# A change to a kernel

A Trainium2 kernel in raw Bass for eight cores. Each change is traced through the code before it is run; then its result is given, and at the end why.

## The inputs

From the reference program:

~~~python
kernel_name = 'mk_seq_postln_d1_jaxref_1024_0634b2'
def setup_inputs(seed: int = 0):
    np.random.seed(seed)
    _w = jnp.asarray
    def _L0_attn_setup():
        import jax, jax.numpy as jnp
        import numpy as np
        B, S, E, H, D = (2, 2048, 1024, 16, 64)
        key = jax.random.key(seed)
        ks = jax.random.split(key, 9)
        sc = 0.02
        return {'x': jax.random.normal(ks[0], (B, S, E), dtype=jnp.float32), 'Wq': jax.random.normal(ks[1], (H, E, D), dtype=jnp.float32) * sc, 'bq': jax.random.normal(ks[2], (H, D), dtype=jnp.float32) * sc, 'Wk': jax.random.normal(ks[3], (H, E, D), dtype=jnp.float32) * sc, 'bk': jax.random.normal(ks[4], (H, D), dtype=jnp.float32) * sc, 'Wv': jax.random.normal(ks[5], (H, E, D), dtype=jnp.float32) * sc, 'bv': jax.random.normal(ks[6], (H, D), dtype=jnp.float32) * sc, 'Wo': jax.random.normal(ks[7], (E, E), dtype=jnp.float32) * sc, 'bo': jax.random.normal(ks[8], (E,), dtype=jnp.float32) * sc}
    _L0_attn_in = _L0_attn_setup()
    def _L0_ffn_setup():
        import jax, jax.numpy as jnp
        import numpy as np
        DIM = 1024
        HIDDEN = 3072
        SCALE = 1.0 / 127.0
        def _dequant(w_int, dtype):
            return w_int.astype(dtype) * jnp.asarray(SCALE, dtype)
        key = jax.random.key(seed)
        k_x, k_g, k_u, k_d = jax.random.split(key, 4)
        x = jax.random.normal(k_x, (4, 2048, DIM), dtype=jnp.float32)
        w_gate = jax.random.randint(k_g, (HIDDEN, DIM), -127, 128, dtype=jnp.int32)
        w_up = jax.random.randint(k_u, (HIDDEN, DIM), -127, 128, dtype=jnp.int32)
        w_down = jax.random.randint(k_d, (DIM, HIDDEN), -127, 128, dtype=jnp.int32)
        return {'x': x, 'w_gate': w_gate, 'w_up': w_up, 'w_down': w_down}
    _L0_ffn_in = _L0_ffn_setup()
    _d = {
        "L0_attn_x": _L0_attn_in["x"],
        "L0_attn_Wq": _L0_attn_in["Wq"],
        "L0_attn_bq": _L0_attn_in["bq"],
        "L0_attn_Wk": _L0_attn_in["Wk"],
        "L0_attn_bk": _L0_attn_in["bk"],
        "L0_attn_Wv": _L0_attn_in["Wv"],
        "L0_attn_bv": _L0_attn_in["bv"],
        "L0_attn_Wo": _L0_attn_in["Wo"],
        "L0_attn_bo": _L0_attn_in["bo"],
        "L0_ffn_w_gate": _L0_ffn_in["w_gate"],
        "L0_ffn_w_up": _L0_ffn_in["w_up"],
        "L0_ffn_w_down": _L0_ffn_in["w_down"],
    }
    _x0 = _d["L0_attn_x"]
    _d["L0_attn_x"] = jax.random.normal(jax.random.fold_in(jax.random.key(seed), 1), (4, 4096, 1024), dtype=_x0.dtype)
    del _x0
    return _d
~~~

## The kernel

This version passes the check below. Parts that the changes do not touch are left out, as marked.

~~~python
import numpy as np
import ml_dtypes
from contextlib import ExitStack
import concourse.bass as bass
import concourse.mybir as mybir
from concourse.bass_utils import run_bass_kernel_spmd
F32 = mybir.dt.float32
BF16 = mybir.dt.bfloat16
I32 = mybir.dt.int32
AF = mybir.ActivationFunctionType
ALU = mybir.AluOpType
SEQ, EMB, NHEAD, DHEAD, HID = 4096, 1024, 16, 64, 3072
NPAIR, NEC, NHC = 8, 8, 24
NQ = 2048
NTC = SEQ // 128
# ... lines 16 to 58 stand in the diff
        self._attention()
        self._network()
    def _first_units(self):
        for i in range(8):
            self._unit('K', 0, i)
            self._unit('V', 0, 2 * i)
            self._unit('V', 0, 2 * i + 1)
            if i % 2:
                self._unit('Q', 0, i // 2)
            if 1 <= i <= 4:
# ... lines 69 to 150 stand in the diff
        def v(g, first, last):
            return [('V', g, i) for i in range(first, last)]
        def rows(qts):
            out = []
            for qt in qts:
                out += [('W', qt, 0), ('W', qt, 1)]
                if qt:
                    out.append(('T', qt - 1))
# ... lines 159 to 174 stand in the diff
            self.pe.append(('G', w))
# ... lines 176 to 196 stand in the diff
            if half:
                self._waves(*range(48, 96))
            for qt in range(8 * half, 8 * half + 8):
                self._unit('Y', qt, 0)
                if qt % 8:
                    self.dve.append(('N', 16 + qt - 1))
                self._unit('Y', qt, 1)
                self.act.append(('R', 16 + qt))
            self.dve.append(('N', 16 + qt))
    def _new(self, *unit):
        self.unit_no[unit] = len(self.units)
        self.units.append(unit)
# ... lines 209 to 215 stand in the diff
def build():
    nc = bass.Bass("TRN2", target_bir_lowering=False)
    es = ExitStack()
    d = {}
    for name, shape, dt in [
        ('x', (8, 128, NEC, 512), F32), ('xq', (NQ, EMB), F32),
        ('wq', (NPAIR, 128, NEC, 128), F32), ('wk', (NPAIR, 128, NEC, 128), F32),
        ('wv', (4, 128, NEC, 256), F32), ('wo', (128, NPAIR, EMB), F32),
        ('bq', (128, NPAIR), F32), ('bk', (128, NPAIR), F32),
# ... lines 225 to 232 stand in the diff
    es.enter_context(nc.sbuf_tensor('arena', [128, 207 * KB], mybir.dt.uint8))
    def place(name, kb, shape, dt):
        return nc.alloc_sbuf_tensor_at(name, list(shape), dt, offset=SBUF0 + int(kb * KB))
    o_allT = place('o_allT', 0, [128, NPAIR, NQ], BF16)
    x1T = place('x1T', 0, [128, NEC, NQ], BF16)
    xT = place('xT', 32, [128, NEC, SEQ], BF16)
    x1 = place('x1', 32, [128, 16, EMB], BF16)
# ... lines 240 to 268 stand in the diff
    st = place('st', 206.78125, [128, 2, 2, 6], F32)
    mv = place('mv', 206.875, [128, 2, 2], F32)
    ln_sb = place('ln_sb', 206.90625, [128, 2, 1], F32)
# ... lines 272 to 279 stand in the diff
        return (hc + 8) % NHC
    plan = Plan()
    ntile = len(plan.tiles)
    def sem(name):
# ... lines 284 to 290 stand in the diff
    sem_wv = [sem(f'sem_wv{i}') for i in range(2)]
    sem_wo = sem('sem_wo')
    sem_wgu = [sem(f'sem_wgu{i}') for i in range(4)]
    sem_wd = sem('sem_wd')
    sem_xq = [sem(f'sem_xq{i}') for i in range(2)]
    sem_unit = sem('sem_unit')
    sem_ev = sem('sem_ev')
    sem_s = sem('sem_s')
# ... lines 299 to 308 stand in the diff
    sem_ln = sem('sem_ln')
    sem_rs = sem('sem_rs')
    sem_n = sem('sem_n')
    sem_g = sem('sem_g')
    sem_u = sem('sem_u')
# ... lines 314 to 321 stand in the diff
            for name, dst in consts:
                sp.dma_start(dst[:], d[name]).then_inc(sem_const, 16)
            sp.wait_ge(sem_xin[7], 16)
            sp.dma_start(bo_sb[:], d['bo']).then_inc(sem_bo, 16)
            for qt in range(16):
                if qt < 2:
                    sp.wait_ge(sem_unit, plan.done('V', 3, 15))
                else:
                    sp.wait_ge(sem_ev, plan.done('W', qt - 2, 1))
                sp.dma_start(xq_sb[:, qt % 2], d['xq'][qt * 128:(qt + 1) * 128]).then_inc(
# ... lines 332 to 338 left out
        def _(pool):
            def load_qk(p):
                if p >= 2:
                    pool.wait_ge(sem_unit, plan.done('K', p - 2, 7))
                    pool.wait_ge(sem_unit, plan.done('Q', p - 2, 3))
                pool.dma_start(wk_sb[:, p % 2], d['wk'][p]).then_inc(sem_wk[p % 2], 16)
                pool.dma_start(wq_sb[:, p % 2], d['wq'][p]).then_inc(sem_wq[p % 2], 16)
            def load_v(g):
                if g >= 2:
                    pool.wait_ge(sem_unit, plan.done('V', g - 2, 15))
                pool.dma_start(wv_sb[:, g % 2], d['wv'][g]).then_inc(sem_wv[g % 2], 16)
            def load_x(b):
                pool.dma_start(xT[:, :, b * 512:(b + 1) * 512], d['x'][b]).then_inc(sem_xin[b], 16)
            def add_bias(qt):
                pool.wait_ge(sem_xq[qt % 2], 16 * (qt // 2 + 1))
                pool.tensor_add(xq_sb[:, qt % 2], xq_sb[:, qt % 2], bo_sb[:]).then_inc(sem_xqb, 1)
            def load_gu(i):
                if i >= 4:
                    pool.wait_ge(sem_u, plan.waves.index((i - 4, 1)) + 1)
# ... lines 358 to 367 stand in the diff
            pool.dma_start(wq_sb[:, 0], d['wq'][0]).then_inc(sem_wq[0], 16)
            for b in range(2, 8):
                load_x(b)
            load_qk(1)
            load_v(2)
            load_qk(2)
            load_qk(3)
# ... lines 375 to 381 stand in the diff
            add_bias(1)
            pool.wait_ge(sem_unit, plan.done('K', 7, 7))
            pool.wait_ge(sem_unit, plan.done('Q', 7, 3))
            for i in range(4):
                load_gu(i)
            for qt in range(2, 9):
                add_bias(qt)
            for i in range(4, 8):
                add_bias(i + 5)
                load_gu(i)
            for qt in range(13, 16):
# ... lines 393 to 399 stand in the diff
                               d['wd'][:, 4 * c:4 * c + 4]).then_inc(sem_wd, 16)
                load_gu(10 + c)
            for i in range(16, 2 * NHC):
# ... lines 403 to 442 stand in the diff
                out = ps[:].bitcast(BF16).rearrange("p (e k) -> p e k", k=128)
                for ec in range(NEC):
                    inst = pe.transpose(out[:, ec, :], x1[:, qt, ec * 128:(ec + 1) * 128], ident[:])
                return inst
            def down(unit, ps):
                _, qt, half = unit
                if qt % 8 == 0 and half == 0:
                    pe.wait_ge(sem_h, 48 * (qt // 8 + 1))
                    pe.wait_ge(sem_wd, 16 * 6)
                for hc in range(NHC):
                    inst = pe.matmul(ps[:], hT[:, hslot(hc), (qt % 8) * 128:(qt % 8 + 1) * 128],
                                     wd_sb[:, hc, half * 512:(half + 1) * 512],
# ... lines 455 to 461 stand in the diff
                if g >= 2:
                    pe.wait_ge(sem_exp, g - 1)
                for kc, c0, n in pieces:
                    for h in range(2):
                        r = slice(64 * h, 64 * h + 64)
                        inst = pe.matmul(ps_s[g % 2][:, h, c0:c0 + n],
                                         K2T[r, p % 2, kc * 128:(kc + 1) * 128],
# ... lines 469 to 511 stand in the diff
                bank, hc = ps_s[w % 2], i % NHC
                q1 = (i // NHC) * 1024 + half * 512
                if w < 2:
                    pe.wait_ge(sem_exp, ntile - 1 + w)
                if half == 0:
                    pe.wait_ge(sem_wgu[i % 4], 32 * (i // 4 + 1))
                if hc == 0:
                    pe.wait_ge(sem_ev, plan.done('T', q1 // 128 + 3))
                if w >= 2:
                    pe.wait_ge(sem_silu, w - 1)
                for ec in range(NEC):
                    inst = pe.matmul(bank[:, 0, :], wgb[:, i % 4, ec, :], x1T[:, ec, q1:q1 + 512],
                                     start=(ec == 0), stop=(ec == NEC - 1))
                inst.then_inc(sem_g, 1)
                if w >= 2:
                    pe.wait_ge(sem_h, w - 1)
                for ec in range(NEC):
                    inst = pe.matmul(bank[:, 1, :], wub[:, i % 4, ec, :], x1T[:, ec, q1:q1 + 512],
# ... lines 530 to 569 stand in the diff
                    act.activation(ln_sb[:, no % 2], mv[:, no % 2, 1:2], AF.Ln,
                                   bias=eps_sb[:]).then_inc(sem_ln, 1)
                    act.wait_ge(sem_ln, no + 1)
                    act.activation(rs[:, no % 2], ln_sb[:, no % 2], AF.Exp,
                                   scale=-0.5).then_inc(sem_rs, 1)
                else:
# ... lines 576 to 578 left out
                    act.activation(gs[:, no % 2], ps_s[no % 2][:, 0, :], AF.Silu,
                                   scale=1.0 / 127.0).then_inc(sem_silu, 1)
        @block.vector
        def _(dve):
            def project(unit, ps):
                kind, a, i = unit
                if kind == 'K':
                    dve.tensor_scalar(K2T[:, a % 2, i * 512:(i + 1) * 512], ps[:],
                                      bk_sb[:, a:a + 1], None, ALU.add).then_inc(sem_ev, 1)
                elif kind == 'Q':
# ... lines 589 to 615 stand in the diff
                    dve.wait_ge(sem_bn, 2 * norm + 2)
                    dve.bn_aggr(mv[:, norm % 2, :], st[:, norm % 2]).then_inc(sem_mv, 1)
            def rows_out(unit, ps, no):
                _, qt, half = unit
                cols = slice(half * 512, (half + 1) * 512)
                if half == 0:
                    dve.wait_ge(sem_xqb, qt + 1)
                    if qt >= 2:
                        dve.wait_ge(sem_n, qt - 1)
                dve.tensor_add(y1[:, qt % 2, cols], ps[:], xq_sb[:, qt % 2, cols]).then_inc(sem_ev, 1)
                dve.wait_ge(sem_ev, no + 1)
                statistics(y1[:, qt % 2, cols], half, qt)
            def down(unit, ps, no):
                _, qt, half = unit
                cols = slice(half * 512, (half + 1) * 512)
                if half == 0 and qt >= NY2:
                    dve.wait_ge(sem_y[qt % NY2], 16 * (qt // NY2))
                dve.scalar_tensor_tensor(y2[:, qt % NY2, cols], ps[:], FS2, x1[:, qt, cols],
                                         ALU.mult, ALU.add).then_inc(sem_ev, 1)
                dve.wait_ge(sem_ev, no + 1)
                statistics(y2[:, qt % NY2, cols], half, 16 + qt)
            dve.wait_ge(sem_const, 16 * len(consts))
            for what, no in plan.dve:
                if what == 'E':
                    unit, ps = plan.units[no], ps_u[no % 2]
                    dve.wait_ge(sem_unit, no + 1)
                    if unit[0] == 'W':
                        rows_out(unit, ps, no)
                    elif unit[0] == 'T':
                        qt = unit[1]
# ... lines 646 to 651 stand in the diff
                        project(unit, ps)
# ... lines 653 to 671 stand in the diff
                    if no < 16:
                        src, dst = y1[:, no % 2], x1[:, no]
                    else:
                        src = dst = y2[:, (no - 16) % NY2]
                    dve.tensor_scalar(dst, src, mv[:, no % 2, 0:1], rs[:, no % 2],
                                      ALU.subtract, ALU.mult).then_inc(sem_n, 1)
                else:
# ... lines 679 to 682 left out
                    if no == 48:
                        dve.wait_ge(sem_unit, plan.done('Y', 7, 1))
                    dve.tensor_mul(hT[:, hslot(i % NHC), q0:q0 + 512], ps_s[no % 2][:, 1, :],
                                   gs[:, no % 2]).then_inc(sem_h, 1)
    es.close()
    return nc
def _prep_shared(inp):
    bf = ml_dtypes.bfloat16
    Wq = np.asarray(inp['L0_attn_Wq'], np.float32)
    Wk = np.asarray(inp['L0_attn_Wk'], np.float32)
    Wv = np.asarray(inp['L0_attn_Wv'], np.float32)
    Wo = np.asarray(inp['L0_attn_Wo'], np.float32)
    bq = np.asarray(inp['L0_attn_bq'], np.float32)
    bk = np.asarray(inp['L0_attn_bk'], np.float32)
    bv = np.asarray(inp['L0_attn_bv'], np.float32)
# ... lines 698 to 701 left out
    def qk_tiles(W):
        fm = np.ascontiguousarray(np.transpose(W, (1, 0, 2)).reshape(EMB, EMB))
        out = np.empty((NPAIR, 128, NEC, 128), np.float32)
        for p in range(NPAIR):
            blk = fm[:, 128 * p:128 * (p + 1)]
            out[p] = blk.reshape(NEC, 128, 128).transpose(1, 0, 2)
        return np.ascontiguousarray(out)
    sh = {}
    sh['wq'] = qk_tiles(Wq)
    sh['wk'] = qk_tiles(Wk)
    vfm = np.transpose(Wv, (1, 0, 2)).reshape(EMB, EMB)
    v1 = vfm.reshape(NEC, 128, EMB).transpose(1, 0, 2)
    sh['wv'] = np.ascontiguousarray(
        v1.reshape(128, NEC, 4, 256).transpose(2, 0, 1, 3))
    sh['wo'] = np.ascontiguousarray(Wo.reshape(NPAIR, 128, EMB).transpose(1, 0, 2))
    sh['bq'] = np.ascontiguousarray(bq.reshape(NPAIR, 128).T)
    sh['bk'] = np.ascontiguousarray(bk.reshape(NPAIR, 128).T)
    sh['bo'] = np.ascontiguousarray(np.broadcast_to(bo.reshape(1, EMB), (128, EMB)))
    sh['bv'] = np.ascontiguousarray(np.broadcast_to(bv.reshape(1, EMB), (128, EMB)))
    sh['wg'] = np.ascontiguousarray(
        wg.reshape(NHC, 128, NEC, 128).transpose(0, 3, 2, 1))
# ... lines 723 to 733 stand in the diff
    return np.concatenate([np.arange(128 * c + 64 * r, 128 * c + 64 * r + 64) for c in range(NTC)])
def _key_order(r):
    own = np.arange(64 * r, 64 * r + 64)
# ... lines 737 to 743 stand in the diff
    sh = _prep_shared(inp)
    in_maps = []
    for c in range(8):
        s, r = c // 2, c % 2
        order = np.concatenate([128 * k + _key_order(r) for k in range(NTC)])
        m = dict(sh)
        m['x'] = np.ascontiguousarray(
            x[s][order].reshape(8, 512, NEC, 128).transpose(0, 3, 2, 1))
        m['xq'] = np.ascontiguousarray(x[s][own_rows(r)])
        m['mk'] = _mask(r)
        in_maps.append(m)
    nc = build()
    res = run_bass_kernel_spmd(nc, in_maps, core_ids=list(range(8)))
    out = np.empty((4, SEQ, EMB), np.float32)
    for c in range(8):
        out[c // 2, own_rows(c % 2)] = np.asarray(res.results[c]['y'])
    return out
~~~

## The check

Each version is built for the chip and then run in the instruction-level simulator with its race detector on. The run must end, and the outputs must be finite and agree with the reference within bounds. A version can fail by a data race, a semaphore race, a deadlock, NaN or inf, wrong values, a read of memory that it has not written, or a refusal by the build. The simulator fills memory that was never written with NaN and refuses most reads of bytes that still belong to an earlier tile.

## Change 1, to the kernel above

~~~diff
--- before.py
+++ after.py
@@ -16,43 +16,37 @@
 SCALE = 0.125
 FS2 = 1.0 / (127.0 * 127.0)
 EPS = 1e-5
-NSLOT = 12
-DIAG = 1.5
-LAG = 3
+NSLOT = 8
 NY2 = 4
 SBUF0 = 16512
 KB = 1024
 class Plan:
+    SIZE = dict(K=8, Q=8, V=8, W=8, Y=24, O=1, T=2)
     def __init__(self):
         self.tiles = []
         self.blocks = []
         self.block_tiles = []
+        self.block_of = []
         self.units = []
         self.unit_no = {}
         self.pe = []
         self.act = []
         self.dve = []
-        self.batches = []
-        self.batch_of = {}
         self.masked = {}
         for p in range(NPAIR):
             for t in range(4):
                 c = 8 * t
-                own = [[(kc, 0, 512)] for kc in range(c + 1)]
-                own += [[(c + 1, 0, 448), (c + 7, 448, 64)], [(c + 2, 0, 384), (c + 6, 384, 128)],
-                        [(c + 3, 0, 320), (c + 5, 320, 192)], [(c + 4, 0, 256)]]
+                own = [[(kc, 0, 512)] for kc in range(c + 2)]
+                own += [[(c + 2, 0, 384), (c + 6, 384, 128)], [(c + 3, 0, 384), (c + 7, 384, 128)],
+                        [(c + 4, 0, 256), (c + 5, 256, 256)]]
                 first = len(self.tiles)
                 for i, pieces in enumerate(own):
                     if i >= c:
                         self.masked[len(self.tiles)] = len(self.masked)
-                    self.tiles.append((p, t, pieces, sum(x[2] for x in pieces), i))
+                    self.tiles.append((p, t, pieces, i))
+                    self.block_of.append(len(self.blocks))
                 self.blocks.append((p, t))
                 self.block_tiles.append(range(first, len(self.tiles)))
-        for b, own in enumerate(self.block_tiles):
-            for i in range(0, len(own) - 1, 4):
-                group = list(own[i:i + 4] if i < len(own) - 5 else own[i:])
-                self.batch_of.update(dict.fromkeys(group, len(self.batches)))
-                self.batches.append((b, group))
         self.waves = [(i, half) for half in range(2) for i in range(4)]
         self.waves += [(i, half) for i in range(4, 2 * NHC) for half in range(2)]
         self._first_units()
@@ -69,82 +63,43 @@
                 self._unit('V', 1, i - 1)
     def _attention(self):
         n = len(self.tiles)
-        units = self._beside()
+        shares = self._shares()
         norms = {}
-        sums = []
-        todo = []
-        nxt = 0
-        def emptied(no):
-            while any(x[1] == no or x[0] == 'B' and self.unit_no['B', x[1][0]] == no for x in todo):
-                self.dve.append(todo.pop(0))
-        def fill(*u):
-            no = self._new(*u)
-            if no >= 2:
-                emptied(no - 2)
-            self.pe.append(('U', no))
-            if u[0] == 'B':
-                todo.extend(('B', (u[1], i)) for i in range(3))
-            else:
-                todo.append(('E', no))
-        def batch(g):
-            b, group = self.batches[nxt]
-            self.pe.append(('PV', nxt))
-            if group[-1] == self.block_tiles[b][-1]:
-                if b and ('B', (b - 1, 2)) in todo:
-                    i = todo.index(('B', (b - 1, 2))) + 1
-                    self.dve.extend(todo[:i])
-                    del todo[:i]
-                self.dve.append(('D', b))
-                sums.append((g, b))
-        def later(g):
-            while todo:
-                what, x = todo.pop(0)
-                self.dve.append((what, x))
-                if what == 'B':
-                    break
-                if self.units[x][0] == 'W' and self.units[x][2] == 1:
-                    norms.setdefault(g, []).append(self.units[x][1])
         for g in range(0, n, 2):
             for m in (g, g + 1):
-                p, t, _, _, place = self.tiles[m]
-                if place == 0:
-                    emptied(self.unit_no['K', p, 2 * t + 1])
-                    emptied(self.unit_no['Q', p, t])
                 self.pe.append(('S', m))
                 self.act.append(('X', m))
             self.act.extend(('R', qt) for qt in norms.get(g - 2, ()))
             for m in (g - 2, g - 1):
                 if m in self.masked:
                     self.dve.append(('M', m))
-            later(g)
             self.dve.extend(('N', qt) for qt in norms.get(g - 4, ()))
-            if nxt < len(self.batches) and self.batches[nxt][1][-1] <= g + 1 - LAG:
-                batch(g)
-                nxt += 1
-                continue
-            for _ in range(2):
-                if units and units[0][0] < g + 2:
-                    fill(*units.pop(0)[1])
-            if sums and sums[0][0] <= g - 2:
-                fill('B', sums.pop(0)[1])
-        assert not units, units
+            ends = g and self.tiles[g - 1][3] == 0
+            if ends:
+                self._products(g - 2)
+            for u, first, last in shares.get(g, ()):
+                if first == 0:
+                    self._new(*u)
+                no = self.unit_no[u]
+                self.pe.append(('U', (no, first, last)))
+                if last == self.SIZE[u[0]]:
+                    self.dve.append(('E', no))
+                    if u[0] == 'W' and u[2] == 1:
+                        norms.setdefault(g, []).append(u[1])
+            if g:
+                if not ends:
+                    self._products(g - 2)
+                self._products(g - 1)
         for m in (n - 2, n - 1):
             self.dve.append(('M', m))
-        assert not sums and not any(g >= n - 4 for g in norms)
-        while todo:
-            later(n)
-        for u in (('W', 4, 0), ('W', 4, 1)):
-            fill(*u)
-            later(n)
-        while nxt < len(self.batches):
-            batch(n)
-            nxt += 1
-        self._waves(0)
-        fill('B', sums[0][1])
-        self.dve.extend(todo)
-        self.act.append(('R', 4))
-        self.dve.append(('N', 4))
-    def _beside(self):
+        self.late = [qt for g in sorted(norms) for qt in norms[g] if g >= n - 4]
+        self.late_r = [qt for g in sorted(norms) for qt in norms[g] if g >= n - 2]
+    def _products(self, m):
+        self.pe.append(('P', m))
+        own = self.block_tiles[self.block_of[m]]
+        if m >= own[-2]:
+            self.dve.append(('D', (self.block_of[m], m - own[-2])))
+    def _shares(self):
         def kq(p):
             return [('K', p, 0), ('K', p, 1), ('Q', p, 0), ('K', p, 2), ('K', p, 3), ('Q', p, 1),
                     ('K', p, 4), ('K', p, 5), ('Q', p, 2), ('K', p, 6), ('K', p, 7), ('Q', p, 3)]
@@ -159,16 +114,42 @@
             return out
         beside = [(0, 66, kq(1) + v(1, 4, 10)), (66, 134, v(1, 10, 16) + kq(2)),
                   (134, 202, kq(3) + v(2, 0, 6)), (202, 270, v(2, 6, 12) + kq(4)),
-                  (270, 338, v(2, 12, 16) + kq(5) + v(3, 0, 2)), (338, 406, v(3, 2, 8) + kq(6)),
-                  (406, 438, v(3, 8, 16)), (438, 474, kq(7)[:9]), (474, 490, kq(7)[9:]),
-                  (492, 536, rows(range(4)) + [('T', 3)])]
-        out = []
+                  (270, 338, v(2, 12, 16) + kq(5) + v(3, 0, 3)), (338, 406, v(3, 3, 9) + kq(6)),
+                  (406, 486, v(3, 9, 16) + kq(7)), (488, 544, rows(range(7)))]
+        out = {}
         for first, last, units in beside:
-            at = [0.0]
-            for g in range(first, last):
-                at.append(at[-1] + (DIAG if g in self.masked else 1))
-            for i, u in enumerate(units):
-                out.append((first + max(j for j, x in enumerate(at) if x <= at[-1] * i / len(units)), u))
+            total = sum(self.SIZE[u[0]] for u in units)
+            steps = range(first, last, 2)
+            done = 0
+            units = list(units)
+            past = 0
+            for i, g in enumerate(steps):
+                room = total * (i + 1) // len(steps) - past
+                while room and units:
+                    size = self.SIZE[units[0][0]]
+                    if size < 8:
+                        share = size
+                    else:
+                        share = min(room, size - done)
+                    out.setdefault(g, []).append((units[0], done, done + share))
+                    done += share
+                    past += share
+                    room = max(room - share, 0)
+                    if done == size:
+                        units.pop(0)
+                        done = 0
+            assert not units
+        for b, own in enumerate(self.block_tiles[:-1]):
+            g = own[-1] // 2 * 2 + 4
+            while True:
+                here = out.setdefault(g, [])
+                at = [i for i, x in enumerate(here) if x[1] == 0]
+                if here and here[-1][2] == self.SIZE[here[-1][0][0]]:
+                    at.append(len(here))
+                if at:
+                    here.insert(at[0], (('O', b), 0, 1))
+                    break
+                g += 2
         return out
     def _waves(self, *ws):
         for w in ws:
@@ -176,21 +157,27 @@
             self.act.append(('G', w))
             self.dve.append(('H', w))
     def _network(self):
-        w = 1
-        for qt in range(5, 16):
-            if qt > 5:
+        n = len(self.tiles)
+        self._products(n - 2)
+        self._products(n - 1)
+        self.act.extend(('R', qt) for qt in self.late_r)
+        self.dve.extend(('N', qt) for qt in self.late)
+        w = 0
+        for qt in range(7, 16):
+            if qt > 7:
                 self._unit('T', qt - 2)
             self._unit('W', qt, 0)
+            if qt > 7:
+                self.dve.append(('N', qt - 1))
             self._unit('W', qt, 1)
+            if qt == 7:
+                self._unit('O', 31)
+            self._waves(w)
             self.act.append(('R', qt))
-            if qt > 5:
-                self.dve.append(('N', qt - 1))
-            if qt != 8:
-                self._waves(w)
-                w += 1
+            w += 1
+        self._unit('T', 14)
         self.dve.append(('N', 15))
         self._waves(w)
-        self._unit('T', 14)
         self._unit('T', 15)
         self._waves(*range(w + 1, 48))
         for half in range(2):
@@ -209,7 +196,7 @@
         return self.unit_no[unit]
     def _unit(self, *unit):
         u = self._new(*unit)
-        self.pe.append(('U', u))
+        self.pe.append(('U', (u, 0, self.SIZE[unit[0]])))
         self.dve.append(('E', u))
     def done(self, *unit):
         return self.unit_no[unit] + 1
@@ -225,8 +212,7 @@
         ('bo', (128, EMB), F32), ('bv', (128, EMB), F32),
         ('wg', (NHC, 128, NEC, 128), I32), ('wu', (NHC, 128, NEC, 128), I32),
         ('wd', (128, NHC, EMB), I32),
-        ('mk', (128, 64), BF16), ('ident', (128, 128), BF16),
-        ('ones_col', (128, 32), BF16), ('pick', (128, 128), BF16),
+        ('mk', (128, 128), BF16), ('ident', (128, 128), BF16),
     ]:
         d[name] = nc.dram_tensor(name, list(shape), dt, kind="ExternalInput").ap()
     y = nc.dram_tensor('y', [NQ, EMB], F32, kind="ExternalOutput").ap()
@@ -240,29 +226,25 @@
     y2 = place('y2', 64, [128, NY2, EMB], F32)
     wgb = place('wgb', 80, [128, 4, NEC, 128], BF16)
     wub = place('wub', 88, [128, 4, NEC, 128], BF16)
-    V2 = place('V2', 96, [128, 2, NTC, 256], BF16)
+    V2 = place('V2', 96, [128, 2, NTC, 4, 65], BF16)
     wo_sb = place('wo_sb', 96, [128, NPAIR, EMB], BF16)
     hT = place('hT', 96, [128, NHC, 1024], BF16)
-    K2T = place('K2T', 128, [128, 2, SEQ], BF16)
-    y1 = place('y1', 128, [128, 2, EMB], F32)
-    Q2T = place('Q2T', 144, [128, 2, NQ], BF16)
+    K2T = place('K2T', 129, [128, 2, SEQ], BF16)
+    y1 = place('y1', 129, [128, 2, EMB], F32)
+    Q2T = place('Q2T', 145, [128, 2, NQ], BF16)
     wd_sb = place('wd_sb', 144, [128, NHC, EMB], BF16)
-    wq_sb = place('wq_sb', 152, [128, 2, NEC, 128], BF16)
-    wk_sb = place('wk_sb', 156, [128, 2, NEC, 128], BF16)
-    wv_sb = place('wv_sb', 160, [128, 2, NEC, 256], BF16)
-    xq_sb = place('xq_sb', 160, [128, 2, EMB], F32)
-    PT = place('PT', 168, [128, NSLOT, 2, 512], BF16)
-    o_sb = place('o_sb', 192, [128, 512], F32)
-    rb_sb = place('rb_sb', 194, [128, 512], F32)
-    den_sb = place('den_sb', 196, [128, 512], BF16)
-    zeros = place('zeros', 197, [128, 512], BF16)
+    wq_sb = place('wq_sb', 153, [128, 2, NEC, 128], BF16)
+    wk_sb = place('wk_sb', 157, [128, 2, NEC, 128], BF16)
+    wv_sb = place('wv_sb', 161, [128, 2, NEC, 256], BF16)
+    xq_sb = place('xq_sb', 161, [128, 2, EMB], F32)
+    PT = place('PT', 169, [128, NSLOT, 2, 512], BF16)
+    o_nat = place('o_nat', 192, [128, 2, 4, 128], BF16)
     bv_sb = place('bv_sb', 198, [128, EMB], F32)
     gs = place('gs', 198, [128, 2, 512], BF16)
     bo_sb = place('bo_sb', 202, [128, EMB], F32)
-    pick_sb = place('pick_sb', 206, [128, 128], BF16)
-    ident = place('ident_sb', 206.25, [128, 128], BF16)
-    mask_sb = place('mask_sb', 206.5, [128, 64], BF16)
-    onescol = place('onescol', 206.625, [128, 32], BF16)
+    ident = place('ident_sb', 206, [128, 128], BF16)
+    mask_sb = place('mask_sb', 206.25, [128, 128], BF16)
+    rec = place('rec', 206.5, [128, 2, 2, 2], F32)
     bq_sb = place('bq_sb', 206.6875, [128, NPAIR], F32)
     bk_sb = place('bk_sb', 206.71875, [128, NPAIR], F32)
     eps_sb = place('eps_sb', 206.75, [128, 1], F32)
@@ -272,8 +254,7 @@
     rs = place('rs', 206.9375, [128, 2, 1], F32)
     ps_s = [es.enter_context(nc.psum_tensor(f'ps_s{i}', [128, 2, 512], F32)) for i in range(2)]
     ps_u = [es.enter_context(nc.psum_tensor(f'ps_u{i}', [128, 512], F32)) for i in range(2)]
-    ps_o = es.enter_context(nc.psum_tensor('ps_o', [128, 512], F32))
-    ps_den = es.enter_context(nc.psum_tensor('ps_den', [128, 512], F32))
+    ps_o = [es.enter_context(nc.psum_tensor(f'ps_o{i}', [128, 2, 2, 65], F32)) for i in range(2)]
     def own(ec, qt):
         return xT[:, ec, qt * 1024:(qt + 1) * 1024].rearrange("p (c k) -> p c k", k=128)[:, :, 0:64]
     def hslot(hc):
@@ -284,7 +265,7 @@
         return es.enter_context(nc.semaphore(name))
     sem_const = sem('sem_const')
     sem_bo = sem('sem_bo')
-    sem_zero = sem('sem_zero')
+    sem_preset = sem('sem_preset')
     sem_xin = [sem(f'sem_xin{i}') for i in range(8)]
     sem_wk = [sem(f'sem_wk{i}') for i in range(2)]
     sem_wq = [sem(f'sem_wq{i}') for i in range(2)]
@@ -299,10 +280,8 @@
     sem_exp = sem('sem_exp')
     sem_mask = sem('sem_mask')
     sem_pv = sem('sem_pv')
-    sem_den = sem('sem_den')
-    sem_o = sem('sem_o')
-    sem_rb = sem('sem_rb')
-    sem_on = sem('sem_on')
+    sem_rec = [sem(f'sem_rec{i}') for i in range(2)]
+    sem_o = [sem(f'sem_o{i}') for i in range(2)]
     sem_xqb = sem('sem_xqb')
     sem_bn = sem('sem_bn')
     sem_mv = sem('sem_mv')
@@ -314,8 +293,7 @@
     sem_silu = sem('sem_silu')
     sem_h = sem('sem_h')
     sem_y = [sem(f'sem_y{i}') for i in range(NY2)]
-    consts = [('bq', bq_sb), ('bk', bk_sb), ('bv', bv_sb), ('mk', mask_sb), ('pick', pick_sb),
-              ('ones_col', onescol), ('ident', ident)]
+    consts = [('bq', bq_sb), ('bk', bk_sb), ('bv', bv_sb), ('mk', mask_sb), ('ident', ident)]
     with nc.Block() as block:
         @block.sync
         def _(sp):
@@ -358,10 +336,11 @@
                 hc = i % NHC
                 pool.dma_start(wgb[:, i % 4], d['wg'][hc]).then_inc(sem_wgu[i % 4], 16)
                 pool.dma_start(wub[:, i % 4], d['wu'][hc]).then_inc(sem_wgu[i % 4], 16)
-            pool.memset(zeros[:], 0.0).then_inc(sem_zero, 1)
-            pool.memset(eps_sb[:], EPS).then_inc(sem_zero, 1)
             pool.dma_start(wk_sb[:, 0], d['wk'][0]).then_inc(sem_wk[0], 16)
             load_x(0)
+            pool.memset(eps_sb[:], EPS).then_inc(sem_preset, 1)
+            for a in range(2):
+                pool.memset(V2[:, a, :, :, 64:65], 1.0).then_inc(sem_preset, 1)
             load_v(0)
             load_x(1)
             load_v(1)
@@ -375,7 +354,7 @@
             load_v(3)
             for p in range(4, NPAIR):
                 load_qk(p)
-            pool.wait_ge(sem_pv, plan.batch_of[plan.block_tiles[4 * 5 + 3][-1]] + 1)
+            pool.wait_ge(sem_pv, plan.block_tiles[4 * 5 + 3][-1] + 1)
             pool.dma_start(wo_sb[:], d['wo']).then_inc(sem_wo, 16)
             pool.wait_ge(sem_bo, 16)
             add_bias(0)
@@ -393,7 +372,7 @@
                 add_bias(qt)
             load_gu(8)
             load_gu(9)
-            pool.wait_ge(sem_pv, len(plan.batches))
+            pool.wait_ge(sem_pv, ntile)
             pool.wait_ge(sem_n, 16)
             for c in range(6):
                 pool.dma_start(wd_sb[:, 4 * c:4 * c + 4],
@@ -403,40 +382,51 @@
                 load_gu(i)
         @block.tensor
         def _(pe):
-            def project(unit, ps):
+            def project(unit, ps, first, last):
                 kind, a, i = unit
                 if kind == 'K':
-                    pe.wait_ge(sem_wk[a % 2], 16 * (a // 2 + 1))
-                    if a == 0:
-                        pe.wait_ge(sem_xin[i], 16)
-                    for ec in range(NEC):
+                    if first == 0:
+                        pe.wait_ge(sem_wk[a % 2], 16 * (a // 2 + 1))
+                        if a == 0:
+                            pe.wait_ge(sem_xin[i], 16)
+                    for ec in range(first, last):
                         inst = pe.matmul(ps[:], wk_sb[:, a % 2, ec, :],
                                          xT[:, ec, i * 512:(i + 1) * 512],
                                          start=(ec == 0), stop=(ec == NEC - 1))
                 elif kind == 'Q':
-                    pe.wait_ge(sem_wq[a % 2], 16 * (a // 2 + 1))
-                    for ec in range(NEC):
+                    if first == 0:
+                        pe.wait_ge(sem_wq[a % 2], 16 * (a // 2 + 1))
+                    for ec in range(first, last):
                         inst = pe.matmul(ps[:].rearrange("p (c k) -> p c k", k=64),
                                          wq_sb[:, a % 2, ec, :], own(ec, i),
                                          start=(ec == 0), stop=(ec == NEC - 1))
                 else:
-                    pe.wait_ge(sem_wv[a % 2], 16 * (a // 2 + 1))
-                    for h in range(2):
+                    if first == 0:
+                        pe.wait_ge(sem_wv[a % 2], 16 * (a // 2 + 1))
+                    for j in range(2 * first, 2 * last):
+                        h, ec = j // NEC, j % NEC
                         c = 2 * i + h
-                        for ec in range(NEC):
-                            inst = pe.matmul(ps[:, h * 256:(h + 1) * 256],
-                                             xT[:, ec, c * 128:(c + 1) * 128],
-                                             wv_sb[:, a % 2, ec, :],
-                                             start=(ec == 0), stop=(ec == NEC - 1))
+                        inst = pe.matmul(ps[:, h * 256:(h + 1) * 256],
+                                         xT[:, ec, c * 128:(c + 1) * 128],
+                                         wv_sb[:, a % 2, ec, :],
+                                         start=(ec == 0), stop=(ec == NEC - 1))
                 return inst
-            def rows_out(unit, ps):
+            def rows_out(unit, ps, first, last):
                 _, qt, half = unit
-                pe.wait_ge(sem_wo, 16)
-                pe.wait_ge(sem_on, 4 * 7 + qt // 4 + 1)
-                for hdc in range(NPAIR):
+                if first == 0:
+                    pe.wait_ge(sem_wo, 16)
+                    pe.wait_ge(sem_ev, plan.done('O', 4 * 7 + qt // 4))
+                for hdc in range(first, last):
                     inst = pe.matmul(ps[:], o_allT[:, hdc, qt * 128:(qt + 1) * 128],
                                      wo_sb[:, hdc, half * 512:(half + 1) * 512],
                                      start=(hdc == 0), stop=(hdc == NPAIR - 1))
+                return inst
+            def block_out(b, ps):
+                for i in range(2):
+                    pe.wait_ge(sem_o[i], b + 1)
+                out = ps[:].bitcast(BF16)
+                for i in range(4):
+                    inst = pe.transpose(out[:, i * 128:(i + 1) * 128], o_nat[:, b % 2, i, :], ident[:])
                 return inst
             def transposed(qt, ps):
                 pe.wait_ge(sem_n, qt + 1)
@@ -455,7 +445,7 @@
                                      start=(hc == 0), stop=(hc == NHC - 1))
                 return inst
             def scores(g):
-                p, t, pieces, _, place = plan.tiles[g]
+                p, t, pieces, place = plan.tiles[g]
                 if place == 0:
                     pe.wait_ge(sem_ev, plan.done('K', p, 2 * t + 1))
                     pe.wait_ge(sem_ev, plan.done('Q', p, t))
@@ -469,43 +459,27 @@
                                          Q2T[r, p % 2, (t + 1) * 512 - n:(t + 1) * 512],
                                          start=True, stop=True, tile_position=(64 * h, 0))
                 inst.then_inc(sem_s, 1)
-            def products(n):
-                b, group = plan.batches[n]
-                p, t = plan.blocks[b]
-                last = plan.block_tiles[b][-1]
-                if plan.tiles[group[0]][4] == 0:
+            def products(g):
+                p, t, pieces, place = plan.tiles[g]
+                b = plan.block_of[g]
+                if place == 0:
                     pe.wait_ge(sem_ev, plan.done('V', p // 2, 4 * t + 3))
                     if b:
-                        pe.wait_ge(sem_o, b)
-                        pe.wait_ge(sem_den, b)
-                for g in group:
-                    if g in plan.masked:
-                        pe.wait_ge(sem_mask, plan.masked[g] + 1)
-                    else:
-                        pe.wait_ge(sem_exp, g + 1)
-                    for kc, c0, n in plan.tiles[g][2]:
+                        for i in range(2):
+                            pe.wait_ge(sem_o[i], b)
+                if g in plan.masked:
+                    pe.wait_ge(sem_mask, plan.masked[g] + 1)
+                else:
+                    pe.wait_ge(sem_exp, g + 1)
+                for kc, c0, n in pieces:
+                    for i in range(n // 128):
+                        qt = 4 - n // 128 + i
                         for h in range(2):
-                            v0 = (p % 2) * 128 + 64 * h
-                            pe.matmul(ps_o[64 * h:64 * h + 64, 512 - n:512],
-                                      V2[:, (p // 2) % 2, kc, v0:v0 + 64],
-                                      PT[:, g % NSLOT, h, c0:c0 + n],
-                                      start=(kc == 0), stop=(g == last),
-                                      tile_position=(0, 64 * h), skip_group_check=True)
-                for g in group:
-                    place = plan.tiles[g][4]
-                    for kc, c0, n in plan.tiles[g][2]:
-                        for h in range(2):
-                            r = 64 * h + 32 * (place % 2)
-                            inst = pe.matmul(ps_den[r:r + 32, 512 - n:512], onescol[:],
-                                             PT[:, g % NSLOT, h, c0:c0 + n],
-                                             start=(place < 2 and n == 512), stop=(g == last),
-                                             tile_position=(0, r), skip_group_check=True)
-                    if t == 0 and place == 0:
-                        for h in range(2):
-                            r = 64 * h + 32
-                            inst = pe.matmul(ps_den[r:r + 32, :], onescol[:], zeros[:],
-                                             start=True, stop=False,
-                                             tile_position=(0, r), skip_group_check=True)
+                            inst = pe.matmul(ps_o[qt // 2][:, qt % 2, h, :],
+                                             PT[:, g % NSLOT, h, c0 + 128 * i:c0 + 128 * i + 128],
+                                             V2[:, (p // 2) % 2, kc, 2 * (p % 2) + h, :],
+                                             start=(kc == 0 and qt % 2 == 0 and h == 0),
+                                             stop=(kc == 8 * t + 2 * qt + 1), skip_group_check=True)
                 inst.then_inc(sem_pv, 1)
             def wave(w):
                 i, half = plan.waves[w]
@@ -530,40 +504,40 @@
                                      start=(ec == 0), stop=(ec == NEC - 1))
                 inst.then_inc(sem_u, 1)
             pe.wait_ge(sem_const, 16 * len(consts))
-            pe.wait_ge(sem_zero, 2)
+            pe.wait_ge(sem_preset, 3)
             for what, no in plan.pe:
                 if what == 'U':
+                    no, first, last = no
                     unit, ps = plan.units[no], ps_u[no % 2]
-                    if no >= 2:
+                    if first == 0 and no >= 2:
                         pe.wait_ge(sem_ev, no - 1)
-                    if unit[0] == 'B':
-                        pe.wait_ge(sem_den, unit[1] + 1)
-                        inst = pe.matmul(ps[:], pick_sb[:], den_sb[:], start=True, stop=True)
+                    if unit[0] == 'O':
+                        inst = block_out(unit[1], ps)
                     elif unit[0] == 'W':
-                        inst = rows_out(unit, ps)
+                        inst = rows_out(unit, ps, first, last)
                     elif unit[0] == 'T':
                         inst = transposed(unit[1], ps)
                     elif unit[0] == 'Y':
                         inst = down(unit, ps)
                     else:
-                        inst = project(unit, ps)
-                    inst.then_inc(sem_unit, 1)
+                        inst = project(unit, ps, first, last)
+                    if last == plan.SIZE[unit[0]]:
+                        inst.then_inc(sem_unit, 1)
                 elif what == 'S':
                     scores(no)
-                elif what == 'PV':
+                elif what == 'P':
                     products(no)
                 else:
                     wave(no)
         @block.scalar
         def _(act):
-            act.wait_ge(sem_zero, 2)
+            act.wait_ge(sem_preset, 3)
             for what, no in plan.act:
                 if what == 'X':
-                    cols = plan.tiles[no][3]
                     act.wait_ge(sem_s, no + 1)
                     if no >= NSLOT:
-                        act.wait_ge(sem_pv, plan.batch_of[no - NSLOT] + 1)
-                    act.activation(PT[:, no % NSLOT, :, 0:cols], ps_s[no % 2][:, :, 0:cols], AF.Exp,
+                        act.wait_ge(sem_pv, no - NSLOT + 1)
+                    act.activation(PT[:, no % NSLOT], ps_s[no % 2][:], AF.Exp,
                                    scale=SCALE).then_inc(sem_exp, 1)
                 elif what == 'R':
                     act.wait_ge(sem_mv, no + 1)
@@ -589,27 +563,20 @@
                     dve.tensor_scalar(Q2T[:, a % 2, i * 512:(i + 1) * 512], ps[:],
                                       bq_sb[:, a:a + 1], None, ALU.add).then_inc(sem_ev, 1)
                 else:
-                    bias = bv_sb[:, a * 256:(a + 1) * 256].unsqueeze(1)
-                    dve.tensor_add(V2[:, a % 2, 2 * i:2 * i + 2, :],
-                                   ps[:].rearrange("p (c f) -> p c f", c=2),
-                                   bias.broadcast_to([128, 2, 256])).then_inc(sem_ev, 1)
-            def normalised(b, part):
-                p, t = plan.blocks[b]
-                no = plan.unit_no['B', b]
-                if part < 2:
-                    cols = slice(part * 256, part * 256 + 256)
-                    if part == 0:
-                        dve.wait_ge(sem_unit, no + 1)
-                        if b:
-                            dve.wait_ge(sem_on, b)
-                    inst = dve.reciprocal(rb_sb[:, cols], ps_u[no % 2][:, cols])
-                    inst.then_inc(sem_rb if part == 0 else sem_ev, 1)
-                else:
-                    dve.wait_ge(sem_rb, b + 1)
-                    dve.wait_ge(sem_ev, no + 1)
-                    dve.wait_ge(sem_o, b + 1)
-                    dve.tensor_mul(o_allT[:, p, t * 512:(t + 1) * 512], o_sb[:],
-                                   rb_sb[:]).then_inc(sem_on, 1)
+                    bias = bv_sb[:, a * 256:(a + 1) * 256].rearrange("p (h f) -> p h f", f=64)
+                    dve.tensor_add(V2[:, a % 2, 2 * i:2 * i + 2, :, 0:64],
+                                   ps[:].rearrange("p (c h f) -> p c h f", c=2, f=64),
+                                   bias.unsqueeze(1).broadcast_to([128, 2, 4, 64])).then_inc(sem_ev, 1)
+            def normalised(b, i):
+                own = plan.block_tiles[b]
+                dve.wait_ge(sem_pv, own[-2 + i] + 1)
+                dve.reciprocal(rec[:, i], ps_o[i][:, :, :, 64]).then_inc(sem_rec[i], 1)
+                if b >= 2:
+                    dve.wait_ge(sem_unit, plan.done('O', b - 2))
+                dve.wait_ge(sem_rec[i], b + 1)
+                dve.tensor_mul(o_nat[:, b % 2, 2 * i:2 * i + 2, :].rearrange("p q (h f) -> p q h f", f=64),
+                               ps_o[i][:, :, :, 0:64],
+                               rec[:, i].unsqueeze(3).broadcast_to([128, 2, 2, 64])).then_inc(sem_o[i], 1)
             def statistics(row, half, norm):
                 dve.bn_stats(st[:, norm % 2, half, :], row).then_inc(sem_bn, 1)
                 if half == 1:
@@ -646,6 +613,10 @@
                         dve.tensor_copy(x1T[:, :, qt * 128:(qt + 1) * 128],
                                         ps[:].bitcast(BF16).rearrange("p (e k) -> p e k", k=128)
                                         ).then_inc(sem_ev, 1)
+                    elif unit[0] == 'O':
+                        p, t = plan.blocks[unit[1]]
+                        dve.tensor_copy(o_allT[:, p, t * 512:(t + 1) * 512],
+                                        ps[:].bitcast(BF16)[:, 0:512]).then_inc(sem_ev, 1)
                     elif unit[0] == 'Y':
                         down(unit, ps, no)
                     else:
@@ -653,19 +624,12 @@
                 elif what == 'M':
                     dve.wait_ge(sem_exp, no + 1)
                     for kc, c0, n in plan.tiles[no][2]:
-                        part = PT[:, no % NSLOT, :, c0:c0 + 64]
+                        k = 64 + 64 * (kc % 2)
+                        part = PT[:, no % NSLOT, :, c0:c0 + k]
                         inst = dve.tensor_mul(part, part,
-                                              mask_sb[:].unsqueeze(1).broadcast_to([128, 2, 64]))
+                                              mask_sb[:, 128 - k:128].unsqueeze(1).broadcast_to([128, 2, k]))
                     inst.then_inc(sem_mask, 1)
                 elif what == 'D':
-                    done = plan.batch_of[plan.block_tiles[no][-1]] + 1
-                    dve.wait_ge(sem_pv, done)
-                    if no:
-                        dve.wait_ge(sem_unit, plan.done('B', no - 1))
-                        dve.wait_ge(sem_on, no)
-                    dve.tensor_copy(den_sb[:], ps_den[:]).then_inc(sem_den, 1)
-                    dve.tensor_copy(o_sb[:], ps_o[:]).then_inc(sem_o, 1)
-                elif what == 'B':
                     normalised(*no)
                 elif what == 'N':
                     dve.wait_ge(sem_rs, no + 1)
@@ -723,11 +687,6 @@
     sh['wu'] = np.ascontiguousarray(
         wu.reshape(NHC, 128, NEC, 128).transpose(0, 3, 2, 1))
     sh['wd'] = np.ascontiguousarray(wd.T.reshape(NHC, 128, EMB).transpose(1, 0, 2))
-    sh['ones_col'] = np.ones((128, 32), bf)
-    pick = np.zeros((128, 128), bf)
-    pick[0:64:32, 0:64] = 1
-    pick[64:128:32, 64:128] = 1
-    sh['pick'] = pick
     sh['ident'] = np.eye(128, dtype=bf)
     return sh
 def own_rows(r):
@@ -737,7 +696,9 @@
     return np.concatenate([own, (own + 64) % 128])
 def _mask(r):
     keys, rows = _key_order(r), np.arange(64 * r, 64 * r + 64)
-    return np.ascontiguousarray((keys[:, None] <= rows[None, :]).astype(ml_dtypes.bfloat16))
+    seen = np.zeros((128, 128), ml_dtypes.bfloat16)
+    seen[:, 64:] = keys[:, None] <= rows[None, :]
+    return seen
 def kernel(**inputs):
     inp = {k: np.asarray(v) for k, v in inputs.items()}
     x = np.asarray(inp['L0_attn_x'], np.float32)
~~~

### Trace

1. The diff, hunk by hunk.
   - Constants: NSLOT goes from 12 to 8; DIAG and LAG go; `SIZE` is added.
   - Tiles: each fills 512 columns; batches go.
   - `_attention`, `_shares`, `_products`: projection units are cut into shares, products are issued per tile, and units 'O' replace 'B'.
   - `_network`: starts at qt 7 with wave 0, with one wave per qt.
   - Memory: V2 gets a 65th column, K2T to PT shift by 1 KiB except wd_sb, `o_nat` and `rec` are new, and `ps_o` is two [128,2,2,65] tensors.
   - Semaphores: sem_preset, sem_rec[2] and sem_o[2] are added; sem_zero, sem_den, sem_rb, sem_on and the single sem_o go.
   - pool: memsets and sem_pv thresholds change. The `add_bias`/`load_gu` loops are not in any hunk.
   - pe, act, dve: shares, `block_out`, new products, mask of 64 or 128 columns, `normalised` per half.
   - Host: the mask becomes [128,128]; pick and ones_col go.

2. Tiles. A block has c+2+3 = c+5 tiles: 5, 13, 21, 29, so 68 per pair and 544 in all. Pieces are 512, 384+128, 384+128 and 256+256, so all of `ps_s` is written before the full-width Exp. For odd kc the mask covers 128 columns, the first 64 of them zero; for even kc it takes `mask_sb[:, 64:128]`. Row group qt holds chunks 2qt and 2qt+1, which agrees.

3. Does a start flag in `ps_o` wipe another group? As the Trainium skill says of PSUM, a first matmul clears the bits of its whole bank on the quadrants it writes. At kc 0 only (qt 0, h 0) and (qt 2, h 0) have start, each the first write of its tensor; the others overwrite on clear bits. For qt 3 the stop falls at c+7 in own[-2], before c+4 and c+5; the skill says last_mm has no observable effect, and `skip_group_check=True` is set. `ps_o[0]` is finished after own[-2], and own[-1] touches only qt 2 and 3. Each tensor is 1040 bytes; whether the allocator pads it to a bank is not printed.

4. Reading the halves: `normalised(b, i)` waits for sem_pv own[-2+i]+1, and the next block's place 0 waits for both sem_o ≥ b+1. `o_nat` slot b%2 waits for done('O', b-2). The reciprocal-to-multiply read is held by sem_rec[i] ≥ b+1. Nothing is open.

5. Space in KiB: V2 is 33280 bytes, 96 to 128.5; K2T 129 to 145; Q2T 145 to 153; wq 153, wk 157, wv/xq 161 to 169; PT 169 to 185; o_nat 192 to 194. mask ends at 206.5, rec takes 32 bytes, bq starts at 206.6875. wd_sb (144 to 192) now meets the K2T tail, but its load waits for sem_pv 544 and sem_n 16, after every score. wo_sb (96 to 112) lies inside V2 slot 0, whose last reader is block 23, which the load waits for. The ones column comes from `memset(V2[:, a, :, :, 64:65], 1.0)`, and PE waits for sem_preset 3; the three increments match.

6. Unit deadlines in `_shares`. Over (406,486) there are 19 units, 152 shares over 40 steps, 3.8 each: V(3,11) ends near g 418 against its block at 426; K(7,1) and Q(7,0) near 448 against 476. O(28) lands at g 484, since the last share there closes a unit, so W(0,0) at 488 finds it earlier in order. T(qt) comes at least three steps after W(qt,1), while N(qt) comes two steps after, so sem_n is met.

7. End of attention. rows(range(7)) is 124 shares over 28 steps. W(6,1) ends in step 542, so late = late_r = [6]. R(6) and N(6) are added in `_network`, before W(7,0). N(7) follows W(8,0), and T(7) comes at qt 9. Normalisation order holds on paper.

8. Weights against the new wave order. `self.waves` starts (0,0),(1,0),(2,0),(3,0),(0,1),..., so (0,1) has index 4. New issue places: wave 0 at qt 7, 1 at qt 8, 2 at qt 9, 3 at qt 10, 4 at qt 11. In the old plan wave 0 preceded qt 5, waves 1, 2, 3 sat at 5, 6, 7, none at 8, and wave 4 at 9.

9. Does anything depend on that placing? On pool, after `for qt in range(2, 9): add_bias(qt)`, comes `for i in range(4, 8): add_bias(i + 5)` then `load_gu(i)`. With i = 4: add_bias(9) brings sem_xqb to 10; load_gu(4) executes `pool.wait_ge(sem_u, plan.waves.index((i - 4, 1)) + 1)`, that is sem_u ≥ 5, meaning wave 4 complete. Only then does add_bias(10) run.

10. The other side: DVE, at E of W(10,0), executes `dve.wait_ge(sem_xqb, qt + 1)` with qt 10, that is ≥ 11. The value is 10 until add_bias(10).

11. Can PE reach wave 4 without that E? PE order from qt 10: T(8), W(10,0), W(10,1), wave 3, T(9), W(11,0), W(11,1), wave 4. T(9) is the second unit after W(10,0), so for its unit number `pe.wait_ge(sem_ev, no - 1)` demands the E of W(10,0). DVE is stopped in that E. Thus PE stops at or before T(9) with sem_u at most 4. Pool waits for 5, DVE waits for pool, PE waits for DVE: a closed cycle.

12. Could another increment break it? sem_u rises only at the end of `wave`, once per wave. sem_xqb rises only in `add_bias`, issued in order on pool. sem_ev counts in DVE order, which is blocked. Under the old placing wave 4 followed W(9), whose bias add preceded load_gu(4), so the same loop could finish. The cycle depends on no timing.

13. Remaining places. `block_out` transposes four bf16 [128,128] blocks into 512 aligned columns, legal for PE. The DVE patterns have at most three free dimensions. x1T shares o_allT's bytes, yet T(qt) writes only columns already read by W(qt). No earlier certain fault appears.

14. Weighing: attention should run through, and the first certain fault is the cycle at qt 10 between load_gu(4), add_bias(10) and wave 4. The unprinted padding of `ps_o` is only a possible earlier refusal. The forecast is a deadlock.

Verdict before the run: it deadlocks (chance of passing: 3 in 100).

### Result

The version deadlocked.

~~~text
DeadlockException: Deadlock detected!
simulate(): machine quiescent with 5 timeline(s) still parked — deadlock:
  Core 0: DVE waits for PL, PL waits for PE, PE waits for DVE.
  Core 0: DVE is stuck at I-16026 (EventSemaphore, just before kernel.py:592): sem_xqb (Sem135) is 10 and must be >= 11. PL I-238 (TensorTensor, kernel.py:332) would add 1, but comes 4 instructions after I-234, where PL is stuck; 5 more instructions would add to it.
  Core 0: PL is stuck at I-234 (EventSemaphore, just before kernel.py:337): sem_u (Sem142) is 4 and must be >= 5. PE I-10065 (Matmult, kernel.py:503) would add 1, but comes 50 instructions after I-10015, where PE is stuck; 91 more instructions would add to it.
  Core 0: PE is stuck at I-10015 (EventSemaphore, just before kernel.py:435): sem_ev (Sem126) is 221 and must be >= 222. DVE I-16028 (TensorTensor, kernel.py:592) would add 1, but comes 2 instructions after I-16026, where DVE is stuck; 50 more instructions would add to it.
  Core 0: SP is stuck at I-110 (EventSemaphore, just before kernel.py:309): sem_ev (Sem126) is 221 and must be >= 223. DVE I-16028 (TensorTensor, kernel.py:592) would add 1, but comes 2 instructions after I-16026, where DVE is stuck; 50 more instructions would add to it.
  Core 0: ACT is stuck at I-14379 (EventSemaphore, just before kernel.py:544): sem_mv (Sem137) is 10 and must be >= 11. DVE I-16038 (BNStatsAggregate, kernel.py:584) would add 1, but comes 12 instructions after I-16026, where DVE is stuck; 21 more instructions would add to it.
~~~

## Trying a fix

Steps 9 to 12 already found it: PL at I-234 is `load_gu(4)` wanting sem_u 5, DVE at I-16026 wants sem_xqb 11, PE at I-10015 is T(9) wanting sem_ev 222. `load_gu(5)` to `load_gu(7)` lag likewise, so the bias adds must move ahead.

~~~diff
--- before.py
+++ after.py
@@ -364,10 +364,10 @@
             for i in range(4):
                 load_gu(i)
-            for qt in range(2, 9):
+            for qt in range(2, 11):
                 add_bias(qt)
             for i in range(4, 8):
-                add_bias(i + 5)
+                add_bias(i + 7)
                 load_gu(i)
-            for qt in range(13, 16):
+            for qt in range(15, 16):
                 add_bias(qt)
             load_gu(8)
~~~

Wave w follows W(w + 7, 1), and `load_gu(i)` for i from 4 to 7 waits for wave i, so `add_bias(i + 7)` now precedes it. The sixteen adds stay in order, each once. `add_bias(11)` needs only W(9,1) evacuated. Wave 8 at qt 15 finds `load_gu(4)` issued. The remaining risk is a fault in the later part, which the deadlock kept from running; the overlaps of hT, wd_sb and y1 look ordered. Chance of passing: 89 in 100.

The patched version passed the check.

The passing run bears out the order cycle as the only fault the check met, and the check met no fault in the feared later part; no chip ran it. All sixteen adds, fourteen of them in these loops, and the loops' eight loads remain, and the change's wave order is kept. `add_bias(i + 6)` would already do by the code, so one bias add more than needed stands ahead of each of `load_gu(4)` to `load_gu(7)` (not run). Moving the waves in `_network` back, so that wave 4 again follows W(9,1), would also break the cycle by the code, but would take back part of the change (not run).

## Why change 1 failed

The rule comes from the code: a wait cannot be met if the increment it needs is queued behind another wait that depends on it in turn. Before the change wave 4 followed W(9,1), whose bias was already added ahead of `load_gu(4)`, so the same pool lines could finish. No timing enters, so a chip would hang too (not run).

The trace in hindsight. The forecast was right. Steps 8 to 11 decided it: the moved waves, the pool's wait for wave 4 and the PE stop at T(9).

Recounting gives 68 tiles per pair, 124 shares over 28 steps, W(6,1) ending in step 542, and index 4 for wave (0,1).

Step 3 left the padding of `ps_o` open because the allocator is not printed. The build accepted the kernel, and the patched version passed with the same tensors, so it was no obstacle to the check.

To carry over. When a change moves work between phases on one engine, rerun every other queue's interleaved waits against the new order, including loops outside the diff: here, whether each bias add needed before wave w stands ahead of the pool wait for wave w.
